# Four-layer graph neural network over 6250 nodes and 106250 edges

A Trainium2 kernel in raw Bass, and a series of changes to it. Each change is traced through the code, then its result is given.

Each of the four layers has an edge pass and a node phase. An edge pass gathers node rows for groups of 512 edges, forms messages on V and A, and has PE multiply them by a selection matrix into PSUM banks 0 to 3, from which the sums are added into `acc`. A node phase cuts the 49 node tiles into 13 blocks of up to four and deals them out to several `Stream` objects, each with its own PSUM banks, buffers and counters, while a small list scheduler fixes the order in which their steps are emitted to the engines. Engines and DMAs are ordered by explicit semaphore waits: a `Counter` holds the value its semaphore will reach, `enter` makes an engine wait for the previous block's compute marks, and `rows_are_out` waits for stores counted by `out`, 16 per DMA.

## The inputs

The reference program's inputs, by name, type and shape:

~~~text
x: float32 [6250, 128]
src: int32 [106250]
dst: int32 [106250]
edge_attr_3: float32 [106250, 3]
edge_attr_64: float32 [106250, 64]
edge_weight: float32 [106250]
L0_gnn_virt_h: float32 [1, 128]
L0_gnn_virt_edge_index: int32 [2, 1]
L0_gnn_Wq: float32 [128, 128]
L0_gnn_bq: float32 [128]
L0_gnn_Wk: float32 [128, 128]
L0_gnn_bk: float32 [128]
L0_gnn_Wv: float32 [128, 128]
L0_gnn_bv: float32 [128]
L1_gnn_W1n: float32 [128, 128]
L1_gnn_b1n: float32 [128]
L1_gnn_W2n: float32 [128, 128]
L1_gnn_b2n: float32 [128]
L1_gnn_W1e: float32 [64, 128]
L1_gnn_b1e: float32 [128]
L1_gnn_W2e: float32 [128, 128]
L1_gnn_b2e: float32 [128]
L1_gnn_gin_eps: float32 []
L1_gnn_rms_w: float32 [128]
L2_gnn_W_up0: float32 [32, 32]
L2_gnn_W_up1: float32 [32, 32]
L2_gnn_mlp_w0: float32 [8, 64]
L2_gnn_mlp_b0: float32 [64]
L2_gnn_mlp_w1: float32 [64, 64]
L2_gnn_mlp_b1: float32 [64]
L2_gnn_mlp_w2: float32 [64, 128]
L2_gnn_mlp_b2: float32 [128]
L2_gnn_W_out0: float32 [64, 32]
L2_gnn_W_out1: float32 [64, 32]
L3_gnn_W_src: float32 [128, 128]
L3_gnn_b_src: float32 [128]
L3_gnn_W_dst: float32 [128, 128]
L3_gnn_b_dst: float32 [128]
L3_gnn_W_v: float32 [128, 128]
L3_gnn_b_v: float32 [128]
~~~

## The kernel

This version passes the check below. Parts that the changes do not touch are left out, as marked.

~~~python
import itertools
from contextlib import ExitStack
import concourse.bass as bass
from concourse import mybir
P = 128
N_NODES = 6250
N_EDGES = 106250
D = 128
BLOCK = 4
STREAMS = 4
X_TILES = 12
N_TILES = -(-N_NODES // P)
GROUP = 4
N_GROUPS = -(-N_EDGES // (P * GROUP))
N_CHUNKS = GROUP * N_GROUPS
USED = -(-N_EDGES // P)
ROUND = 10
SPAN = 5
CHUNK_TILES = -(-N_CHUNKS // P)
CHUNKS_PAD = CHUNK_TILES * P
ROWS = (N_TILES + 1) * P
N_BLOCKS = -(-N_TILES // BLOCK)
LONG_ROUND = 16
LEAD0, LEAD2 = 7, 6
FULL_TILES = N_NODES // P
REST = N_NODES - FULL_TILES * P
HEADS0, HDIM0 = 8, 16
ED = 64
MUL, NB, RH = 32, 8, 64
SQ3 = 3.0 ** 0.5
AVG = 16.0
FAR = 1 << 20
STEP = 2.0 ** 106
LOW = -3.0e38
LN_EPS = 1e-5
RMS_EPS = 1.1920929e-07
# ... lines 37 to 39 left out
ALU = mybir.AluOpType
ACT = mybir.ActivationFunctionType
AX = mybir.AxisListType
DVE_ENGINE = mybir.EngineType.DVE
PE_ENGINE = mybir.EngineType.PE
SP_ENGINE = mybir.EngineType.SP
ACT_ENGINE = mybir.EngineType.Activation
ds = bass.ds
HAND_OVER = 0.15
A_NODE = "destinations are numbers of nodes"
W0 = D + HEADS0 + 1
W2 = 2 * D
W = 2 * D
class Counter:
    def __init__(self, sem, by=1, base=0):
        self.sem, self.by, self.base, self.at, self.per, self.round = sem, by, base, 0, 0, 0
    def did(self, instruction):
        instruction.then_inc(self.sem, self.by)
        self.at += self.by
        return self, self.at
def wait(engine, *marks):
    last = {}
    for counter, at in marks:
        last[counter] = max(at, last.get(counter, 0))
    for counter, at in last.items():
        engine.wait_ge(counter.sem, counter.round * counter.per + (counter.base + at))
class Phase(ExitStack):
# ... lines 67 to 69 left out
    def sb(self, name, shape, dt=F32):
        return self.enter_context(self.nc.sbuf_tensor(f"{self.tag}_{name}", shape, dt))
    def sem(self, name):
        self.sems.append(self.nc.alloc_semaphore(f"{self.tag}_{name}"))
        return self.sems[-1]
# ... lines 75 to 84 left out
    def at(self, k):
        return self.u % k
    def turn(self, k):
        return self.i * (self.per_round // k) + self.u // k
    def upto(self, k):
        return self.i * self.per_round + (self.u + k + 1)
# ... lines 91 to 106 left out
def build(nc, a):
    PE, V, A, G, SP = nc.tensor, nc.vector, nc.scalar, nc.gpsimd, nc.sync
    ENGINES = (PE, V, A, G, SP)
    earlier, cleared = [], Counter(nc.alloc_semaphore("cleared"))
    root = ExitStack()
    def dram(name, shape, dt=F32):
        return nc.dram_tensor(name, shape, dt).ap()
# ... lines 114 to 124 left out
    def by_tile(table):
        return table.rearrange("(t p) d -> p t d", p=P)
    def carry(engine, sem):
        engine.sem_inc(sem, 1)
    def sb(ctx, name, shape, dt=F32):
        return ctx.enter_context(nc.sbuf_tensor(name, shape, dt))
# ... lines 131 to 147 left out
    banks = root.enter_context(nc.psum_tensor("banks", [P, 8, 512], F32))
    bank = [banks[:, i, :] for i in range(8)]
    def summed_tiles(half, tiles):
        return acc[:, half, tiles.start * P:tiles.stop * P].rearrange("p (t d) -> p t d", d=P)
    def summed_tile(half, tile):
        return acc[:, half, tile * P:(tile + 1) * P]
    def vec_row(v):
        return v.rearrange("(a n) -> a n", a=1).to_broadcast([P, v.shape[0]])
    def vec_col(v):
        return v.rearrange("(n a) -> n a", a=1)
    def counters(ctx):
        return lambda name, by=1: Counter(ctx.sem(name), by)
    own_made, w_qkv, b_qkv = [], w_sdv, b_sdv
    def tables(ctx, closing, loaded_x, loaded_kv, loaded_b, loaded_q, made_ident, cleared_x):
        make = counters(ctx)
        pe, v, act, g = make("pe"), make("v"), make("act"), make("g")
# ... lines 164 to 169 left out
        def load_x(engine, n):
            lo = n * X_TILES
            engine.dma_start(x[:, lo:lo + X_TILES, :], a["x"][lo * P:(lo + X_TILES) * P, :]
                             .rearrange("(t p) d -> p t d", p=P)).then_inc(loaded_x[n], 16)
        def load_w(n, name, sem):
            A.dma_start(w_qkv[:, n * D:(n + 1) * D], a[f"L0_gnn_W{name}"]).then_inc(sem, 16)
# ... lines 176 to 182 left out
        load_b(2, "q", loaded_q)
        G.memset(x[:, FULL_TILES:, :], 0.0).then_inc(cleared_x, 1)
        load_x(SP, 0)
        load_x(SP, 1)
# ... lines 187 to 190 left out
        load_x(SP, 3)
        SP.wait_ge(cleared_x, 1)
        SP.dma_start(x[0:REST, FULL_TILES, :], a["x"][FULL_TILES * P:N_NODES, :]).then_inc(loaded_x[-1], 16)
        wait(SP, m_base)
        with nc.allow_non_contiguous_dma(reason="one destination of each chunk, once"):
# ... lines 196 to 204 left out
        G.affine_select(out=ident[:], in_=ident[:], compare_op=ALU.not_equal, fill=1.0,
                        base=0, pattern=[[-1, P]], channel_multiplier=1).then_inc(made_ident, 1)
        cleared = [g.did(G.memset(to[:], 0.0)) for to in (w_up, w_out)]
        cleared.append(g.did(G.memset(acc[:], 0.0)))
# ... lines 209 to 227 left out
        for n, (lo, (of, to, end, ready)) in enumerate(itertools.product((0, GROUP), turned)):
            hi = min(lo + GROUP, CHUNK_TILES)
            to_bank = bank[6 + n % 2]
            yield PE, 0.14 * (hi - lo)
            PE.wait_ge(made_ident, 1)
            wait(PE, ready, *copied[n - 2:n - 1])
            for q in range(lo, hi):
# ... lines 235 to 256 left out
                               .rearrange("(q p) e -> p q e", p=P), reset[:]))
        closing += [(d_out, d_out.at), base_in, *copied, *cleared]
    def sliced(t, k):
        return t[:, 0:k.size]
    class Stream:
        def __init__(self, ctx, number, n_streams):
            self.ctx, self.number = ctx, number
            self.pe, self.v, self.act, self.g = (Counter(ctx.sem(f"{n}{number}")) for n in ("pe", "v", "act", "g"))
            self.out = Counter(ctx.sem(f"out{number}"), 16)
            self.small = self.sb("small", [P, 5, BLOCK])
            self.stats = self.sb("stats", [P, BLOCK, 6])
            self.mean_var = self.sb("mean_var", [P, BLOCK, 2])
            self.n_banks = 2 if n_streams <= STREAMS else 1
            self.bank = [bank[self.n_banks * number + n % self.n_banks] for n in range(2)]
        def sb(self, name, shape, dt=F32):
            return self.ctx.sb(f"{name}{self.number}", shape, dt)
        def start(self, block):
            self.first = block * BLOCK
            self.size = min(BLOCK, N_TILES - self.first)
            self.own = slice(self.first, self.first + self.size)
            self.last_block = [(c, c.at) for c in (self.pe, self.v, self.act, self.g) if c.at]
            self.last_out = [(self.out, self.out.at)] if self.out.at else []
            self.entered = []
        def enter(self, engine):
            if engine not in self.entered:
                self.entered.append(engine)
                wait(engine, *self.last_block)
        def rows_are_out(self, engine):
            wait(engine, *self.last_out)
        def flat(self, n):
            return self.bank[n][:, 0:self.size * P]
        def wide(self, n):
            return self.flat(n).rearrange("p (t d) -> p t d", d=P)
        def transpose(self, of, to, n, ready=()):
            yield PE, 0.14 * self.size
            self.enter(PE)
# ... lines 293 to 300 left out
        def project(self, pairs, n, ready):
# ... lines 302 to 307 left out
            return self.pe.did(m)
        def inverse_root(self, of, factor, eps, ready):
            col, root_of = (self.small[:, n, 0:self.size] for n in (0, 1))
            yield A, 0.25
# ... lines 312 to 317 left out
        def layernorm(self, z, to, ready):
# ... lines 319 to 336 left out
            return m
        def project2(self, xt, ready, w, bias, to):
            done = []
            for j in range(0, self.size, 2):
                n = min(2, self.size - j)
                ps = self.bank[1 - j // 2 % 2]
                yield PE, 0.45 * n
                wait(PE, *(ready if j < 2 * self.n_banks else done[-1:]))
                for k in range(n):
                    m = PE.matmul(ps[:, k * 2 * D:(k + 1) * 2 * D], xt(j + k), w, start=True, stop=True)
                m = self.pe.did(m)
                yield V, 0.35 * n
                if j == 0:
                    self.enter(V)
                    self.rows_are_out(V)
                wait(V, m)
                done.append(self.v.did(V.tensor_tensor(to[:, j:j + n, :], ps[:, 0:n * 2 * D].rearrange("p (t d) -> p t d", t=n),
                                                       tiles_of(bias, n), ALU.add)))
            return done
    def node_phase(tag, make, n_streams=STREAMS, also=None, begin=0.0, late=None, also_begin=0.0):
        with Phase(nc, tag, earlier) as ctx:
            def blocks(k, steps):
                for b in range(k.number, N_BLOCKS, n_streams):
                    k.start(b)
                    yield from steps()
            def age(s):
                return chained[s].first if chained[s] else -1
            streams = [Stream(ctx, s, n_streams) for s in range(n_streams)]
            chained = [None] * bool(also) + streams
            closing = []
            chains = ([also(ctx, closing)] if also else []) + [blocks(k, make(k)) for k in streams]
            upcoming = [next(chain) for chain in chains]
            chain_free, engine_free = [also_begin] * bool(also) + [begin] * n_streams, {e: 0.0 for e in ENGINES}
            while any(upcoming):
                at, _, s = min((max(chain_free[s], engine_free[step[0]]), age(s), s)
                               for s, step in enumerate(upcoming) if step)
                engine, weight = upcoming[s]
                engine_free[engine] = at + weight
                chain_free[s] = at + weight + HAND_OVER
                upcoming[s] = next(chains[s], None)
            if late:
                for e in (PE, V):
                    wait(e, *[(c, c.at) for k in streams for c in (k.pe, k.v, k.act)])
                late(ctx)
            for k in streams:
                for e in ENGINES:
                    wait(e, *[(c, c.at) for c in (k.pe, k.v, k.act, k.g, k.out) if c.at])
            for e in ENGINES:
                wait(e, *closing)
            ctx.end()
    def spread(col, width=D):
        return col.unsqueeze(2).to_broadcast([P, col.shape[1], width])
    def tiles_of(row, n):
        return row.unsqueeze(1).to_broadcast([P, n, row.shape[1]])
    def project_own(ctx, w, bias, table):
        pe, v, out = Counter(ctx.sem("pe_own")), Counter(ctx.sem("v_own")), Counter(ctx.sem("out_own"), 16)
        done = []
        for b in range(N_BLOCKS):
            own = slice(b * BLOCK, min((b + 1) * BLOCK, N_TILES))
            n = own.stop - own.start
            to = bank[b % 6][:, 0:n * P]
            if b >= 6:
                wait(PE, done[b - 6])
            for j in range(n):
                m = PE.matmul(to[:, j * P:(j + 1) * P], xt[:, own.start + j, :], w, start=True, stop=True)
            m = pe.did(m)
            wait(V, m)
            done.append(v.did(V.tensor_tensor(xt[:, own, :], to.rearrange("p (t d) -> p t d", t=n), tiles_of(bias, n), ALU.add)))
            wait(SP, done[-1])
            out.did(SP.dma_start(by_tile(table)[:, own, :], xt[:, own, :]))
        for e in (PE, V):
            wait(e, done[-1])
        return [done[-1], (out, out.at)]
    def project0():
        loaded_x = [nc.alloc_semaphore(f"loaded_x{n}") for n in range(FULL_TILES // X_TILES + 1)]
        loaded_kv, loaded_b, loaded_q, made_ident, cleared_x = (
            nc.alloc_semaphore(n) for n in ("loaded_kv", "loaded_b", "loaded_q", "made_ident", "cleared_x"))
        def make(k):
            kv = k.sb("kv", [P, BLOCK, 2 * D])
            def steps():
                yield PE, 0.1
                if k.first == 0:
                    PE.wait_ge(made_ident, 1)
                    PE.wait_ge(loaded_kv, 32)
                for n in range(k.first // X_TILES, (k.first + k.size - 1) // X_TILES + 1):
                    PE.wait_ge(loaded_x[n], 16)
                if k.first == 0:
                    yield V, 0.1
                    V.wait_ge(loaded_b, 32)
                ready = yield from k.transpose(lambda j: x[:, k.first + j, :], xt[:, k.own, :], 0)
                done = yield from k.project2(lambda j: xt[:, k.first + j, :], [ready], w_qkv[:, 0:2 * D], b_qkv[:, 0:2 * D], kv)
                yield SP, 0.4
                wait(SP, *done)
                k.out.did(SP.dma_start(by_tile(kv_t)[:, k.own, :], sliced(kv, k)))
            return steps
        def queries(ctx):
            for e in (PE, V):
                e.wait_ge(loaded_q, 32)
            own_made.append(project_own(ctx, w_qkv[:, 2 * D:], b_qkv[:, 2 * D:], q_t))
        node_phase("proj0", make, 6, lambda ctx, closing: tables(ctx, closing, loaded_x, loaded_kv, loaded_b, loaded_q, made_ident, cleared_x),
                   late=queries, also_begin=8.0)
    def after0():
        per_node, normed = [], []
        def sums_by_node(ctx, closing):
            make = counters(ctx)
            pe, v, act = make("pe_z"), make("v_z"), make("act_z")
            turned = bank[7][:, 0:N_TILES * (HEADS0 + 1)].rearrange("p (t h) -> p t h", h=HEADS0 + 1)
            zs, zi = (ctx.sb(n, [P, N_TILES, HEADS0]) for n in ("zs", "zi"))
            deg, root_of = (ctx.sb(n, [P, N_TILES]) for n in ("deg", "root_of"))
# ... lines 446 to 462 left out
            closing.append(m)
        def make(k):
            z, t1 = k.sb("z", [P, BLOCK, D]), k.sb("t1", [P, BLOCK, D + 1])
            def by_head(t):
                return t.rearrange("p t (h c) -> p t h c", h=HEADS0)
            def steps():
                yield PE, 0.3 * k.size
                k.enter(PE)
                for j in range(k.size):
                    m = PE.transpose(k.bank[0][:, j * P:(j + 1) * P], summed_tile(0, k.first + j), ident[:])
                m = k.pe.did(m)
                yield V, 0.7
                k.enter(V)
                wait(V, m, per_node[1])
                m = k.v.did(V.tensor_tensor(by_head(sliced(z, k)), by_head(k.wide(0)),
                                            per_node[0][:, k.own, :].unsqueeze(3).to_broadcast([P, k.size, HEADS0, HDIM0]),
                                            ALU.mult))
                yield G, 1.4
                k.enter(G)
                wait(G, m)
                m = k.g.did(G.tensor_tensor(sliced(z, k), sliced(z, k), x[:, k.own, :], ALU.add))
                m = yield from k.layernorm(z, lambda j: x[:, k.first + j, :], [m])
                yield G, 1.4
                k.rows_are_out(G)
                wait(G, m)
                m = k.g.did(G.tensor_tensor(t1[:, 0:k.size, 1:], x[:, k.own, :], tiles_of(b2e[:], k.size), ALU.add))
                yield V, 0.2
                k.rows_are_out(V)
                wait(V, normed[0])
                k.v.did(V.tensor_copy(t1[:, 0:k.size, 0:1], inv_root_deg[:, k.own].unsqueeze(2)))
                yield A, 0.4 * k.size
                wait(A, m, normed[0])
                for j in range(k.size):
                    m = k.act.did(A.activation(t1[:, j, 1:], t1[:, j, 1:], ACT.Copy,
                                               scale=inv_root_deg[:, k.first + j:k.first + j + 1]))
                yield SP, 0.4
                wait(SP, m, (k.v, k.v.at))
                k.out.did(SP.dma_start(by_tile(x1_t)[:, k.own, :], sliced(t1, k)))
            return steps
        node_phase("after0", make, 7, sums_by_node)
    def after1():
        def make(k):
            h, ht, z, xb, sq = (k.sb(n, [P, BLOCK, D]) for n in ("h", "ht", "z", "xb", "sq"))
            t2 = k.sb("t2", [P, BLOCK, D])
            def steps():
                yield G, 1.4
                k.enter(G)
                mxb = k.g.did(G.tensor_tensor(sliced(xb, k), x[:, k.own, :], tiles_of(b2n[:], k.size), ALU.add))
                yield G, 1.4
                mxe = k.g.did(G.tensor_scalar(sliced(sq, k), x[:, k.own, :], eps1[:], None, ALU.mult))
                yield PE, 0.5 * k.size
                k.enter(PE)
                for j in range(k.size):
                    to = k.bank[0][:, j * P:(j + 1) * P]
                    PE.matmul(to, summed_tile(0, k.first + j), ident[:], start=True, stop=False)
                    m = PE.matmul(to, summed_tile(1, k.first + j), w2e[:], start=False, stop=True)
                m = k.pe.did(m)
                yield V, 0.2 * k.size
                k.enter(V)
                wait(V, m, mxe)
                for j in range(k.size):
                    m = k.v.did(V.scalar_tensor_tensor(out=z[:, j, :], in0=k.wide(0)[:, j, :],
                                                       scalar=inv_root_deg[:, k.first + j:k.first + j + 1],
                                                       in1=sq[:, j, :], op0=ALU.mult, op1=ALU.add))
                ready = yield from k.transpose(lambda j: z[:, j, :], ht, 0, [m])
                yield PE, 1.0
                wait(PE, ready)
                m = k.pe.did(PE.matmul(k.flat(1), w1n[:], sliced(ht, k).rearrange("p t d -> p (t d)"),
                                       start=True, stop=True))
                yield A, 0.7
                wait(A, m)
                m = k.act.did(A.activation(sliced(h, k).rearrange("p t d -> p (t d)"), k.flat(1), ACT.Relu,
                                           bias=b1n[:]))
                m = yield from k.project([(h, w2n[:])], 0, [m])
                yield V, 0.7
                wait(V, m, mxb)
                m = k.v.did(V.tensor_tensor(sliced(z, k), k.wide(0), sliced(xb, k), ALU.add))
                yield G, 1.4
                wait(G, m)
                mg = k.g.did(G.tensor_tensor(sliced(xb, k), sliced(z, k), tiles_of(rms_w[:], k.size), ALU.mult))
                yield A, 0.7
                wait(A, m)
                m = k.act.did(A.activation(sliced(sq, k), sliced(z, k), ACT.Square))
                yield V, 0.7
                wait(V, m)
                m = k.v.did(V.tensor_reduce(k.small[:, 2, 0:k.size], sliced(sq, k), AX.X, ALU.add))
                m = yield from k.inverse_root(k.small[:, 2, 0:k.size], 1.0 / D, rms_eps, [m])
                yield V, 1.2
                wait(V, m, mg)
                for j in range(k.size):
                    m = k.v.did(V.scalar_tensor_tensor(out=z[:, j, :], in0=xb[:, j, :], scalar=k.small[:, 0, j:j + 1],
                                                       in1=x[:, k.first + j, :], op0=ALU.mult, op1=ALU.add))
                m = yield from k.layernorm(z, lambda j: x[:, k.first + j, :], [m])
                ready = yield from k.transpose(lambda j: x[:, k.first + j, :], ht, 1, [m])
                m = yield from k.project([(ht, w_up[:])], 0, [ready])
                k.rows_are_out(A)
                yield A, 0.7
                wait(A, m)
                m = k.act.did(A.activation(sliced(t2, k), k.wide(0), ACT.Copy))
                yield SP, 0.4
                wait(SP, m)
                k.out.did(SP.dma_start(by_tile(up_t)[:, k.own, :], sliced(t2, k)))
            return steps
        node_phase("after1", make, 6)
    def after2():
        def make(k):
            z = k.sb("z", [P, BLOCK, D])
            t3 = k.sb("t3", [P, BLOCK, 2 * D])
            w_sv, b_sv = w_sdv[:, 0:2 * D], b_sdv[:, 0:2 * D]
            def steps():
                yield PE, 0.5 * k.size
                k.enter(PE)
                for j in range(k.size):
                    to = k.bank[0][:, j * P:(j + 1) * P]
                    PE.matmul(to, summed_tile(0, k.first + j), w_out[:, 0, :], start=True, stop=False)
                    m = PE.matmul(to, summed_tile(1, k.first + j), w_out[:, 1, :], start=False, stop=True)
                m = k.pe.did(m)
                yield G, 1.2
                k.enter(G)
                wait(G, m)
                k.g.did(G.memset(acc[:, :, k.own.start * P:k.own.stop * P], 0.0))
                yield V, 0.7
                k.enter(V)
                wait(V, m)
                m = k.v.did(V.tensor_tensor(sliced(z, k), k.wide(0), x[:, k.own, :], ALU.add))
                m = yield from k.layernorm(z, lambda j: x[:, k.first + j, :], [m])
                ready = yield from k.transpose(lambda j: x[:, k.first + j, :], xt[:, k.own, :], 1, [m])
                done = yield from k.project2(lambda j: xt[:, k.first + j, :], [ready], w_sv, b_sv, t3)
                yield SP, 0.4
                wait(SP, *done)
                k.out.did(SP.dma_start(by_tile(fsv_t)[:, k.own, :], sliced(t3, k)))
            return steps
        node_phase("after2", make, 6, late=lambda ctx: own_made.append(
            project_own(ctx, w_sdv[:, 2 * D:], b_sdv[:, 2 * D:], fdst_t)))
    def after3():
        inverted, minus, DIRECT = [], [], 3
        def inverses(ctx, closing):
            make = counters(ctx)
            v, act = make("v_i"), make("act_i")
            tiny = ctx.sb("tiny", [P, 1])
            m_tiny = v.did(V.memset(tiny[:], 1e-5))
            minus.append(ctx.sb("minus", [P, P]))
            minus.append(v.did(V.tensor_scalar(minus[0][:], ident[:], -1.0, None, ALU.mult)))
            blocks = [slice(b * BLOCK, min((b + 1) * BLOCK, N_TILES)) for b in range(DIRECT, N_BLOCKS)]
            yield A, 0.65 * len(blocks)
            wait(A, m_tiny)
            ready = [act.did(A.activation(xt[:, own, :], summed_tiles(0, own), ACT.Ln, bias=tiny[:])) for own in blocks]
            yield A, 0.65 * len(blocks)
            for own, m in zip(blocks, ready):
                wait(A, m)
                inverted.append(act.did(A.activation(xt[:, own, :], xt[:, own, :], ACT.Exp, scale=-1.0)))
            closing.append(minus[1])
        def make(k):
            z, y = (k.sb(n, [P, BLOCK, D]) for n in ("z", "y"))
            def steps():
                if k.first < DIRECT * BLOCK:
                    yield V, 3.9
                    k.enter(V)
                    m = k.v.did(V.tensor_scalar(sliced(z, k), summed_tiles(0, k.own), -1.0, -1e-30, ALU.mult, ALU.add))
                    wait(V, m)
                    m = k.v.did(V.reciprocal(sliced(z, k), sliced(z, k)))
                else:
                    yield V, 1.5
                    k.enter(V)
                    n = k.first // BLOCK - DIRECT
                    wait(V, inverted[n])
                    m = k.v.did(V.scalar_tensor_tensor(out=sliced(z, k), in0=summed_tiles(0, k.own), scalar=1e-30,
                                                       in1=xt[:, k.own, :], op0=ALU.add, op1=ALU.mult))
                    wait(V, m)
                    m = k.v.did(V.scalar_tensor_tensor(out=sliced(z, k), in0=sliced(z, k), scalar=2.0, in1=xt[:, k.own, :],
                                                       op0=ALU.subtract, op1=ALU.mult))
                yield G, 1.4
                k.enter(G)
                wait(G, m)
                m = k.g.did(G.tensor_tensor(sliced(z, k), sliced(z, k), summed_tiles(1, k.own), ALU.mult))
                yield PE, 0.5 * k.size
                k.enter(PE)
                wait(PE, m, minus[1])
                for j in range(k.size):
                    to = k.bank[0][:, j * P:(j + 1) * P]
                    PE.matmul(to, z[:, j, :], minus[0][:], start=True, stop=False)
                    m = PE.matmul(to, ident[:], x[:, k.first + j, :], start=False, stop=True)
                m = k.pe.did(m)
                m = yield from k.layernorm(k.wide(0), lambda j: y[:, j, :], [m])
                yield SP, 0.4
                wait(SP, m)
                whole = min(k.size, FULL_TILES - k.first)
                if whole:
                    k.out.did(SP.dma_start(a["out"][k.first * P:(k.first + whole) * P, :]
                                           .rearrange("(t p) d -> p t d", p=P), y[:, 0:whole, :]))
                if whole < k.size:
                    k.out.did(SP.dma_start(a["out"][FULL_TILES * P:N_NODES, :], y[0:REST, whole, :]))
            return steps
        node_phase("after3", make, 6, inverses)
    def edges_of(g, i):
        return P if not isinstance(g.n, int) else min(P, max(0, N_EDGES - (g.n * GROUP + i) * P))
    class EdgePass:
        def __init__(self, ctx, table, width, slots=ROUND, fixed=(), sels=SPAN, own=0, cleared=False,
                     per_round=ROUND, sel=None, rows=None):
            self.ctx, self.sb, self.sem, self.table = ctx, ctx.sb, ctx.sem, table
            self.slots, self.sels, self.width, self.per_round = slots, sels, width, per_round
            self.half = per_round // 2
            self.rounds = (2 * ROUND // per_round, N_GROUPS // per_round)
# ... lines 666 to 678 left out
            for to, of in fixed:
                SP.dma_start(to, of).then_inc(self.s_load, 16)
            self.loads = 16 * len(fixed)
            self.cleared = cleared
# ... lines 683 to 687 left out
        def indices(self, g):
# ... lines 689 to 696 left out
            SP.dma_start(self.index[:, other * half:(other + 1) * half],
                         src_c[:, ds((g.n + self.half) * GROUP, half)]).then_inc(self.s_index[other], 16)
        def gather(self, g, s_free, s_ahead=None, lead=0):
            self.indices(g)
            u = g.at(self.slots)
            h = g.u // self.half % 2
            from_ring = g.old(self.from_ring)
            if g.u % self.half == 0 and from_ring:
                G.wait_ge(self.s_index[h], (g.turn(self.per_round) - self.rounds[0] + 1 + h) * 16)
            if g.old(self.slots):
                G.wait_ge(s_free, g.upto(-self.slots))
            if s_ahead is not None and g.old(lead):
                G.wait_ge(s_ahead, g.upto(-lead))
            carry(G, self.s_carry)
            for i in range(GROUP):
                at = (g.u % self.per_round) * GROUP + i
                n = edges_of(g, i)
                if not n:
                    continue
                index = self.index[0:n, at:at + 1] if from_ring else src_c[0:n, g.n * GROUP + i:g.n * GROUP + i + 1]
                G.indirect_dma_start(out=self.rows[0:n, u, i, 0:self.width], out_offset=None, in_=self.table,
                                     in_offset=bass.IndirectOffsetOnAxis(ap=index, axis=0)
                                     ).then_inc(self.s_rows[u], 16)
        def row(self, g):
            return self.rows[:, g.at(self.slots)]
# ... lines 722 to 726 left out
        def summed(self, engine, g, k):
            engine.wait_ge(self.s_sums[-1], g.upto(k))
# ... lines 729 to 756 left out
        def place(self, g, i):
            return 2 * g.r2 + i // 2, i % 2 * W
        def scatter(self, g, parts):
            for i in range(GROUP):
                n_bank, col = self.place(g, i)
                if i % 2 == 0 and g.old(2):
                    PE.wait_ge(self.s_added[i + 1], g.upto(-2))
                for k, rows in enumerate(parts(i)):
                    m = PE.matmul(bank[n_bank][0:rows.shape[1], col + k * P:col + (k + 1) * P], rows,
                                  self.place_of_sel(g)[:, i, :], start=True, stop=True)
                if i % 2:
                    m.then_inc(self.s_sums[i // 2], 1)
        def add(self, i, s_scaled=None):
            def stage(g):
                if i == 0:
# ... lines 772 to 806 left out
    def edges0():
        with Phase(nc, "e0", earlier) as ctx:
            ps = EdgePass(ctx, kv_t, 2 * D, cleared=True)
            B_Q, B_S = (4, 5), (6, 7)
# ... lines 811 to 815 left out
                ps.sem(n) for n in ("q", "prod", "dots", "clip", "score", "msg", "ones"))
            near = ps.sb("near", [P, SPAN, GROUP, P], BF16)
            QS = SPAN
            apart, sel_t = ps.sb("apart", [P, GROUP, P]), ps.sb("sel_t", [P, 2, GROUP, P])
            q_rows = ps.sb("q_rows", [P, QS, GROUP, D])
            s_q_rows = [ps.sem(f"q_rows{u}") for u in range(QS)]
            s_near, s_kept = [ps.sem(f"near{u}") for u in range(SPAN)], [ps.sem(f"kept{u}") for u in range(2)]
            s_t, s_apart = ps.sem("t"), ps.sem("apart")
            distance, at_zero = ps.selector()
            V.memset(banks[:, 0:4, :], 0.0).then_inc(ones, 1)
            V.memset(msg[:, :, :, W0 - 1], 1.0).then_inc(ones, 1)
            PE.wait_ge(ones, 2)
            def gather(g):
                ps.gather(g, s_msg, s_q, LEAD0)
                if g.old(SPAN):
                    SP.wait_ge(s_apart, g.upto(-SPAN))
                SP.dma_start(near[:, g.at(SPAN)].rearrange("p i e -> p (i e)"),
                             near_d[ds(g.n, 1), :].to_broadcast([P, GROUP * P])).then_inc(s_near[g.at(SPAN)], 16)
            def load_queries(g):
                bases = ps.bases(g, SP_ENGINE)
                if not g.old(1):
# ... lines 837 to 841 left out
            def turn(g):
# ... lines 843 to 847 left out
                if g.old(2):
                    A.wait_ge(s_q, g.upto(-2))
                    A.wait_ge(s_kept[g.r2], g.turn(2) * 16)
                A.activation(sel_t[:, g.r2], apart[:], ACT.Relu, bias=ones_col[:], scale=-1.0).then_inc(s_t, 1)
            def keep(g):
                SP.wait_ge(s_t, g.upto(0))
# ... lines 854 to 877 left out
            def score(g):
                V.wait_ge(s_dots, g.upto(0))
                if g.old(2):
                    V.wait_ge(s_score, g.upto(-2))
                V.tensor_scalar(clip[:, g.r2, :], dots[:], -20.0, 20.0, ALU.max, ALU.min).then_inc(s_clip, 1)
                A.wait_ge(s_clip, g.upto(0))
                if g.old(SPAN):
                    ps.summed(A, g, -SPAN)
                of = clip[:, g.r2, :].rearrange("p (i h) -> p i h", i=GROUP)
                A.activation(msg[:, g.at(SPAN), :, D:D + HEADS0], of, ACT.Exp, scale=0.25)
                if g.old(2):
                    A.wait_ge(s_msg, g.upto(-2))
                A.activation(scores(g), of, ACT.Exp, scale=0.25).then_inc(s_score, 1)
            def scores(g):
                return bank[B_S[g.r2]][:, 0:GROUP * HEADS0].rearrange("p (i h) -> p i h", i=GROUP)
            def message(g):
                V.wait_ge(s_score, g.upto(0))
                V.tensor_tensor(msg[:, g.at(SPAN), :, 0:D].rearrange("p i (h c) -> p i h c", c=HDIM0),
                                ps.row(g)[:, :, D:2 * D].rearrange("p i (h c) -> p i h c", c=HDIM0),
                                scores(g).unsqueeze(3).to_broadcast([P, GROUP, HEADS0, HDIM0]),
                                ALU.mult).then_inc(s_msg, 1)
            def sums(g):
                PE.wait_ge(s_msg, g.upto(0))
                PE.wait_ge(ps.s_sel, g.upto(0))
                ps.scatter(g, lambda i: [msg[:, g.at(SPAN), i, 0:D], msg[:, g.at(SPAN), i, D:]])
            raw = ps.sb("raw", [P, 2, MUL])
            later = [(w_sdv[:, n * D:(n + 1) * D], a[f"W_{name}_t"]) for n, name in enumerate(("src", "v", "dst"))]
            later += [(b_sdv[:, n * D:(n + 1) * D], vec_row(a[f"L3_gnn_b_{name}"])) for n, name in enumerate(("src", "v", "dst"))]
            loads = [(w2e[:], a["L1_gnn_W2e"]), (w1n[:], a["L1_gnn_W1n"]), (w2n[:], a["L1_gnn_W2n"]),
                      (b2e[:], vec_row(a["L1_gnn_b2e"])), (b2n[:], vec_row(a["L1_gnn_b2n"])),
                      (rms_w[:], vec_row(a["L1_gnn_rms_w"])), (b1n[:], vec_col(a["L1_gnn_b1n"])),
                      (eps1[:], a["gin_eps"].to_broadcast([P, 1])), (w_up[0:MUL, 0:MUL], a["L2_gnn_W_up0"])]
            loads += [(w_up[MUL + c:P:3, MUL + MUL * c:2 * MUL + MUL * c], a["L2_gnn_W_up1"]) for c in range(3)]
            loads += [(raw[rows, half, :], a[f"L2_gnn_W_{of}"]) for rows, half, of in (
# ... lines 912 to 916 left out
            def load_weights(g):
                if isinstance(g.n, int):
                    for n, (to, of) in enumerate(loads[2 * g.n:2 * g.n + 2], 2 * g.n):
                        if n == first_later:
                            wait(SP, *own_made[0])
                        SP.dma_start(to, of).then_inc(s_w, 16)
            def make_weights(g):
                if not isinstance(g.n, int) or g.n != ROUND + 2:
                    return
                V.wait_ge(s_w, 16 * len(loads))
                V.tensor_scalar(w_up[:], w_up[:], MUL ** -0.5, None, ALU.mult).then_inc(s_made, 1)
                V.tensor_scalar(eps1[:], eps1[:], 1.0, None, ALU.add).then_inc(s_made, 1)
                scale = (2 * MUL) ** -0.5 / AVG
                V.tensor_scalar(w_out[0:2 * MUL, 0, 0:MUL], raw[0:2 * MUL, 0, :], scale, None, ALU.mult).then_inc(s_made, 1)
                for c, (lo, half) in enumerate(((2 * MUL, 0), (0, 1), (2 * MUL, 1))):
                    for row, factor in ((lo, scale * SQ3), (lo + MUL, scale)):
                        V.tensor_scalar(w_out[row:row + MUL, half, MUL + c:P:3], raw[row:row + MUL, half, :], factor,
                                        None, ALU.mult).then_inc(s_made, 1)
            ps.run([(0, gather), (1, load_queries), (2, queries_to_edges), (5, sums), (6, ps.add(0)), (4, message),
                    (6, ps.add(1)), (3, products), (6, ps.add(2)), (3, dot), (6, ps.add(3)), (3, score),
# ... lines 937 to 939 left out
    def edges1():
        with Phase(nc, "e1", earlier) as ctx:
            w1 = ctx.sb("w1", [ED + 1, D])
            ATTRS = 5
# ... lines 944 to 953 left out
            B_H, B_IOTA = (4, 5), 7
            V.memset(attr, 1.0).then_inc(ones, 1)
            for e in (PE, SP):
                e.wait_ge(ones, 1)
            V.tensor_copy(bank[B_IOTA][:, 0:P], node_iota[:]).then_inc(ones, 1)
            V.wait_ge(ones, 2)
            def select(g):
                ps.select(g, bank[B_IOTA][:, 0:P])
            def gather(g):
                ps.gather(g, ps.s_sums[-1])
# ... lines 964 to 984 left out
            def sums(g):
                PE.wait_ge(s_relu, g.upto(0))
                PE.wait_ge(ps.s_sel, g.upto(0))
                ps.scatter(g, lambda i: [ps.row(g)[:, i, 1 + k * D:1 + (k + 1) * D] for k in range(2)])
# ... lines 989 to 994 left out
            def radial(g):
# ... lines 996 to 1000 left out
                if q:
                    wait(V, (pe, pe.at), (act, act.at), (v, v.at), (d_emb, d_emb.at))
                V.wait_ge(s_floats, 16 * (q + 1))
                m = v.did(V.tensor_tensor(squares, part, part, ALU.mult))
# ... lines 1005 to 1009 left out
                m = act.did(A.activation(norm, norm, ACT.Sqrt))
                wait(A, mc, *([(d_emb, d_emb.at)] if q else []))
                for j in range(NB):
                    me = act.did(A.activation(emb[:, j, :], clipped, ACT.Square, scale=float(1 - NB),
# ... lines 1014 to 1027 left out
                me = v.did(V.tensor_tensor(emb, emb, inside.unsqueeze(1).to_broadcast([P, NB, P]), ALU.mult))
                wait(A, mt, *([(d_rhat, d_rhat.at)] if q else []))
                mr = act.did(A.activation(rhat[:].rearrange("p e c -> p c e"),
                                          bank[6][:, 0:3 * P].rearrange("p (c e) -> p c e", c=3), ACT.Copy))
# ... lines 1032 to 1045 left out
    def edges2():
        with Phase(nc, "e2", earlier) as ctx:
# ... lines 1048 to 1067 left out
            MSGS = 4
            EMBS = 2
# ... lines 1070 to 1076 left out
            B_H, B_W = (4, 5), (6, 7)
            distance, at_zero = ps.selector(in_place=True)
            V.memset(h2[RH:RH + 1, :, :], 1.0).then_inc(ones, 1)
            PE.wait_ge(ones, 1)
            def gather(g):
                ps.gather(g, s_msg, s_w, LEAD2)
# ... lines 1083 to 1133 left out
            def message(g):
                return msg[:, g.at(MSGS)]
# ... lines 1136 to 1173 left out
    def edges3():
        with Phase(nc, "e3", earlier) as ctx:
            ps = EdgePass(ctx, fsv_t, 2 * D, sels=2, cleared=True)
            EDGES = GROUP * P
# ... lines 1178 to 1189 left out
            B_A, B_D = (4, 5), (6, 7)
            distance, at_zero = ps.selector()
            V.memset(top[:, SPAN - 1, :], LOW)
            V.memset(resets[:, :, EDGES:], 0.0).then_inc(start, 1)
            V.tensor_scalar(minus[:], ident[:], -1.0, None, ALU.mult).then_inc(start, 1)
            for e in (V, A, PE):
                e.wait_ge(start, 2)
            def gather(g):
                if g.old(SPAN):
                    SP.wait_ge(s_a, g.upto(-SPAN))
                SP.dma_start(sel_t[:, g.at(SPAN)].rearrange("p i e -> p (i e)"),
                             sel_d[ds(g.n, 1), :, :].rearrange("g p e -> (g p) e")).then_inc(s_t[g.at(SPAN)], 16)
                ps.gather(g, ps.s_sums[-1])
            def load_far(g):
# ... lines 1204 to 1208 left out
                for i in range(GROUP):
                    SP.dma_start(far[:, g.r2, i, :], fdst_t[ds(bases[i], P), :]).then_inc(s_far[g.r2], 16)
            def load_resets(g):
                if g.old(2):
# ... lines 1213 to 1256 left out
            def shrinks(g):
                A.wait_ge(s_top, g.upto(0))
                if g.old(1):
                    A.wait_ge(s_shrink, g.upto(-1))
                A.activation(rise[:], top_before(g), ACT.Relu, bias=top[:, g.at(SPAN), 0:1], scale=-1.0).then_inc(s_rise, 1)
                A.wait_ge(s_rise, g.upto(0))
                if g.old(2):
                    A.wait_ge(s_scaled, g.upto(-2))
                A.activation(shrink[:, g.r2:g.r2 + 1], rise[:], ACT.Exp, scale=-1.0).then_inc(s_shrink, 1)
            def scaled(g):
                bases = ps.bases(g, ACT_ENGINE)
# ... lines 1268 to 1270 left out
                to = acc[:, :, ds(bases[0], 1)]
                A.activation(to, to, ACT.Copy, scale=shrink[:, g.r2:g.r2 + 1]).then_inc(s_scaled, 1)
            def below_top(g):
                PE.wait_ge(s_top, g.upto(0))
# ... lines 1275 to 1283 left out
            def exps(g):
                A.wait_ge(s_d, g.upto(0))
                A.activation(ps.row(g)[:, :, 0:D], quad(B_D[g.r2]), ACT.Exp)
                A.activation(bank[B_D[g.r2]], bank[B_D[g.r2]], ACT.Exp).then_inc(s_exp, 1)
            def message(g):
                V.wait_ge(s_exp, g.upto(0))
                values = ps.row(g)[:, :, D:2 * D]
                V.tensor_tensor(values, values, quad(B_D[g.r2]), ALU.mult).then_inc(s_msg, 1)
# ... lines 1292 to 1310 left out
_WEIGHTS = ["L0_gnn_Wq", "L0_gnn_bq", "L0_gnn_Wk", "L0_gnn_bk", "L0_gnn_Wv", "L0_gnn_bv",
# ... lines 1312 to 1315 left out
def kernel(**inputs):
# ... lines 1317 to 1341 left out
    aps = {name: nc.dram_tensor(f"in_{name}", v.shape, _mybir.dt.from_np(v.dtype), kind="ExternalInput").ap()
           for name, v in arrays.items()}
    aps["out"] = nc.dram_tensor("out_x", (N_NODES, D), F32, kind="ExternalOutput").ap()
# ... lines 1345 to 1348 left out
~~~

## The check

Each version is built for the chip and then run in the instruction-level simulator with its race detector on. The run must end, and the outputs must be finite and agree with the reference within bounds. A version can fail by a data race (a PSUM bank conflict among them), a semaphore race, a deadlock, NaN or inf, wrong values, a read of memory that it has not written, or a refusal by the build. The simulator fills memory that was never written with NaN and refuses most reads of bytes that still belong to an earlier tile.

## Change 1, to the kernel above

~~~diff
--- before.py
+++ after.py
@@ -47,7 +47,8 @@
 ds = bass.ds
 HAND_OVER = 0.15
 A_NODE = "destinations are numbers of nodes"
-W0 = D + HEADS0 + 1
+ZS = HEADS0 + 1
+W0 = ZS + D
 W2 = 2 * D
 W = 2 * D
 class Counter:
@@ -822,9 +823,8 @@
             s_near, s_kept = [ps.sem(f"near{u}") for u in range(SPAN)], [ps.sem(f"kept{u}") for u in range(2)]
             s_t, s_apart = ps.sem("t"), ps.sem("apart")
             distance, at_zero = ps.selector()
-            V.memset(banks[:, 0:4, :], 0.0).then_inc(ones, 1)
-            V.memset(msg[:, :, :, W0 - 1], 1.0).then_inc(ones, 1)
-            PE.wait_ge(ones, 2)
+            V.memset(msg[:, :, :, HEADS0], 1.0).then_inc(ones, 1)
+            PE.wait_ge(ones, 1)
             def gather(g):
                 ps.gather(g, s_msg, s_q, LEAD0)
                 if g.old(SPAN):
@@ -884,7 +884,7 @@
                 if g.old(SPAN):
                     ps.summed(A, g, -SPAN)
                 of = clip[:, g.r2, :].rearrange("p (i h) -> p i h", i=GROUP)
-                A.activation(msg[:, g.at(SPAN), :, D:D + HEADS0], of, ACT.Exp, scale=0.25)
+                A.activation(msg[:, g.at(SPAN), :, 0:HEADS0], of, ACT.Exp, scale=0.25)
                 if g.old(2):
                     A.wait_ge(s_msg, g.upto(-2))
                 A.activation(scores(g), of, ACT.Exp, scale=0.25).then_inc(s_score, 1)
@@ -892,14 +892,14 @@
                 return bank[B_S[g.r2]][:, 0:GROUP * HEADS0].rearrange("p (i h) -> p i h", i=GROUP)
             def message(g):
                 V.wait_ge(s_score, g.upto(0))
-                V.tensor_tensor(msg[:, g.at(SPAN), :, 0:D].rearrange("p i (h c) -> p i h c", c=HDIM0),
+                V.tensor_tensor(msg[:, g.at(SPAN), :, ZS:].rearrange("p i (h c) -> p i h c", c=HDIM0),
                                 ps.row(g)[:, :, D:2 * D].rearrange("p i (h c) -> p i h c", c=HDIM0),
                                 scores(g).unsqueeze(3).to_broadcast([P, GROUP, HEADS0, HDIM0]),
                                 ALU.mult).then_inc(s_msg, 1)
             def sums(g):
                 PE.wait_ge(s_msg, g.upto(0))
                 PE.wait_ge(ps.s_sel, g.upto(0))
-                ps.scatter(g, lambda i: [msg[:, g.at(SPAN), i, 0:D], msg[:, g.at(SPAN), i, D:]])
+                ps.scatter(g, lambda i: [msg[:, g.at(SPAN), i, ZS:], msg[:, g.at(SPAN), i, 0:D]])
             raw = ps.sb("raw", [P, 2, MUL])
             later = [(w_sdv[:, n * D:(n + 1) * D], a[f"W_{name}_t"]) for n, name in enumerate(("src", "v", "dst"))]
             later += [(b_sdv[:, n * D:(n + 1) * D], vec_row(a[f"L3_gnn_b_{name}"])) for n, name in enumerate(("src", "v", "dst"))]
~~~

The change puts the scores and the constant one ahead of the messages in `msg`, passes columns `0:D` as the second part of `scatter`, and drops the memset of banks 0 to 3. Two things are to be checked: whether every bank element that `ps.add` reads has been written by a matmul, and whether no later reader of `acc` depends on partitions past `HEADS0` in its second half.

`scatter` runs for all four `i`, and `place` gives bank `2 * g.r2 + i // 2` and column `i % 2 * W`, with `W` = 256. Now `msg[..., ZS:]` is 137 - 9 = 128 columns wide and `msg[..., 0:D]` is 128. Each matmul therefore covers 128 partitions, at columns 0, 128, 256 and 384 of a bank. Every element of banks 0 to 3 comes from a matmul. The second part mixes scores, the one and 119 message columns; A raises `s_score` after the scores, `message` waits for it, and `sums` waits for `s_msg`. The remaining memset meets `PE.wait_ge(ones, 1)`.

In the second half of `acc`, rows 0 to 7 keep the score sums and row 8 the count; rows 9 to 127 hold finite sums. `after0` transposes `summed_tile(0, ...)`, and `turned` has `HEADS0 + 1` = 9 columns per tile, room for nine rows. `edges1` scatters 128-wide parts into both halves, where layer 0 had already left 128 and nine rows of sums, so trusting `acc` to be zero would have given wrong values already.

Verdict: it passes the check.

Result: the version passed the check.

## Change 2, to the kernel above

~~~diff
--- before.py
+++ after.py
@@ -263,6 +263,7 @@
             self.ctx, self.number = ctx, number
             self.pe, self.v, self.act, self.g = (Counter(ctx.sem(f"{n}{number}")) for n in ("pe", "v", "act", "g"))
             self.out = Counter(ctx.sem(f"out{number}"), 16)
+            self.places = 1
             self.small = self.sb("small", [P, 5, BLOCK])
             self.stats = self.sb("stats", [P, BLOCK, 6])
             self.mean_var = self.sb("mean_var", [P, BLOCK, 2])
@@ -275,7 +276,8 @@
             self.size = min(BLOCK, N_TILES - self.first)
             self.own = slice(self.first, self.first + self.size)
             self.last_block = [(c, c.at) for c in (self.pe, self.v, self.act, self.g) if c.at]
-            self.last_out = [(self.out, self.out.at)] if self.out.at else []
+            out = self.out.at - 16 * (self.places - 1)
+            self.last_out = [(self.out, out)] if out > 0 else []
             self.entered = []
         def enter(self, engine):
             if engine not in self.entered:
@@ -412,8 +414,10 @@
         loaded_kv, loaded_b, loaded_q, made_ident, cleared_x = (
             nc.alloc_semaphore(n) for n in ("loaded_kv", "loaded_b", "loaded_q", "made_ident", "cleared_x"))
         def make(k):
-            kv = k.sb("kv", [P, BLOCK, 2 * D])
+            places = k.sb("kv", [P, 2, BLOCK, 2 * D])
+            k.places = 2
             def steps():
+                kv = places[:, k.out.at // 16 % 2]
                 yield PE, 0.1
                 if k.first == 0:
                     PE.wait_ge(made_ident, 1)
@@ -433,7 +437,7 @@
             for e in (PE, V):
                 e.wait_ge(loaded_q, 32)
             own_made.append(project_own(ctx, w_qkv[:, 2 * D:], b_qkv[:, 2 * D:], q_t))
-        node_phase("proj0", make, 6, lambda ctx, closing: tables(ctx, closing, loaded_x, loaded_kv, loaded_b, loaded_q, made_ident, cleared_x),
+        node_phase("proj0", make, 3, lambda ctx, closing: tables(ctx, closing, loaded_x, loaded_kv, loaded_b, loaded_q, made_ident, cleared_x),
                    late=queries, also_begin=8.0)
     def after0():
         per_node, normed = [], []
~~~

The change runs `proj0` on three streams instead of six, gives each stream two alternating places for `kv`, and shortens the wait in `rows_are_out` by one store. Two things are to be checked: whether `out` reaching 16 less than `out.at` means that the store from the place about to be rewritten has finished, and whether `project2` finds both of a stream's banks drained before its matmuls write them.

Stream 1 takes blocks 1, 4, 7 and 10, and `k.out.at // 16 % 2` gives them places 0, 1, 0 and 1. At block 4 `out.at` is 16, `out` is 0 and `last_out` is empty. SP issues that block's store after `wait(SP, *done)`, which concerns V only, so block 1's store may still be running. At block 7 `out.at` is 32 and V waits for 16 on `out1`.

Both stores add to `out1`, one per DMA engine. The Trainium skill's page on DMA says that two transfers in flight on one semaphore can fill each other's count. Eight engines done with both stores make 16 while eight still read place 0 for block 1, and V overwrites it. Streams 0 and 2 share this fault at blocks 6 and 8; stream 1 gets ahead, since block 0 costs stream 0 `yield V, 0.1` and its transposes are ready at 0.5 against 0.35.

The banks hold: `enter(PE)` waits for the previous block's adds, and `ready` marks the copy from bank 0 into `xt`. The wait for 16 is a semaphore race.

Verdict: it fails with a semaphore race.

Result: the version failed with a semaphore race.

~~~text
SemaphoreRace: DVE (I-299) waits for semaphore $120 proj0_out1 >= 16, which can be met by SP (I-137) (incremented it to 16) and also by SP (I-241) (incremented it to 32): on hardware the wait may pass after either.
~~~

## Change 3, to the kernel above

~~~diff
--- before.py
+++ after.py
@@ -263,6 +263,7 @@
             self.ctx, self.number = ctx, number
             self.pe, self.v, self.act, self.g = (Counter(ctx.sem(f"{n}{number}")) for n in ("pe", "v", "act", "g"))
             self.out = Counter(ctx.sem(f"out{number}"), 16)
+            self.places = 1
             self.small = self.sb("small", [P, 5, BLOCK])
             self.stats = self.sb("stats", [P, BLOCK, 6])
             self.mean_var = self.sb("mean_var", [P, BLOCK, 2])
@@ -412,8 +413,10 @@
         loaded_kv, loaded_b, loaded_q, made_ident, cleared_x = (
             nc.alloc_semaphore(n) for n in ("loaded_kv", "loaded_b", "loaded_q", "made_ident", "cleared_x"))
         def make(k):
-            kv = k.sb("kv", [P, BLOCK, 2 * D])
+            places = k.sb("kv", [P, 2, BLOCK, 2 * D])
+            k.places = 2
             def steps():
+                kv = places[:, k.out.at // 16 % 2]
                 yield PE, 0.1
                 if k.first == 0:
                     PE.wait_ge(made_ident, 1)
@@ -433,7 +436,7 @@
             for e in (PE, V):
                 e.wait_ge(loaded_q, 32)
             own_made.append(project_own(ctx, w_qkv[:, 2 * D:], b_qkv[:, 2 * D:], q_t))
-        node_phase("proj0", make, 6, lambda ctx, closing: tables(ctx, closing, loaded_x, loaded_kv, loaded_b, loaded_q, made_ident, cleared_x),
+        node_phase("proj0", make, 3, lambda ctx, closing: tables(ctx, closing, loaded_x, loaded_kv, loaded_b, loaded_q, made_ident, cleared_x),
                    late=queries, also_begin=8.0)
     def after0():
         per_node, normed = [], []
~~~

The change runs `proj0` on three streams instead of six and alternates each stream's `kv` between two places, leaving `last_out` as it was. Two things are to be checked: whether the wait in `rows_are_out` covers every store that still reads the place V writes next, and whether `project2`, with two banks per stream, may start its second pair of tiles after waiting for `ready` alone.

Stream 0 takes blocks 0, 3, 6, 9 and 12, which use places 0, 1, 0, 1, 0. `start` sets `last_out` to the full `out.at`: 16 at block 3, 32 at block 6, 48 at block 9. Each store adds 16 in all, so the awaited value needs every increment of every store issued so far. V waits at `j == 0`, before the block's first write into `kv`, and the stream's next store is issued only after V's adds through `wait(SP, *done)`. Only one store of a stream can be unfinished at a time, and none reads either of its places when V writes them.

With three streams `n_banks` is 2, and a stream owns banks `2 * number` and the one after it, 0 to 5 in total. `project2` sends `j` = 0 to `bank[1]` and `j` = 2 to `bank[0]`. `bank[1]` was last read by the previous block's add, which `enter(PE)` in `transpose` waits for through `last_block`. `bank[0]` holds this block's transposes; `ready` marks their copy into `xt`, which PE needs anyway. Both writes find drained banks.

Verdict: it passes the check.

Result: the version passed the check.

## Change 4, on top of change 3

~~~diff
--- before.py
+++ after.py
@@ -276,7 +276,8 @@
             self.size = min(BLOCK, N_TILES - self.first)
             self.own = slice(self.first, self.first + self.size)
             self.last_block = [(c, c.at) for c in (self.pe, self.v, self.act, self.g) if c.at]
-            self.last_out = [(self.out, self.out.at)] if self.out.at else []
+            out = self.out.at - 16 * (self.places - 1)
+            self.last_out = [(self.out, out)] if out > 0 else []
             self.entered = []
         def enter(self, engine):
             if engine not in self.entered:
@@ -436,7 +437,7 @@
             for e in (PE, V):
                 e.wait_ge(loaded_q, 32)
             own_made.append(project_own(ctx, w_qkv[:, 2 * D:], b_qkv[:, 2 * D:], q_t))
-        node_phase("proj0", make, 3, lambda ctx, closing: tables(ctx, closing, loaded_x, loaded_kv, loaded_b, loaded_q, made_ident, cleared_x),
+        node_phase("proj0", make, 6, lambda ctx, closing: tables(ctx, closing, loaded_x, loaded_kv, loaded_b, loaded_q, made_ident, cleared_x),
                    late=queries, also_begin=8.0)
     def after0():
         per_node, normed = [], []
~~~

The change returns `proj0` to six streams with two `kv` places each, and makes `last_out` leave the newest store out of the wait. Two things are to be checked: whether six double-sized `kv` buffers fit in SBUF beside the other tensors of the phase, and whether 16 on `out0` means that block 0's store has finished when block 12 rewrites its place.

One `kv` place is 4 * 256 * 4 = 4096 bytes per partition, so six streams with two places take 48 KiB. The 49 node tiles, at 512 bytes each, take 24.5 KiB in each of `x` and `xt`; `acc` has `N_TILES + 1` = 50 tiles in each of its two halves and takes 50 KiB. These large tensors come to 147 KiB, below the 208 KiB that the Trainium skill's SBUF page calls usable.

Stream 0 takes blocks 0, 6 and 12; every other stream takes two. Block 6 starts with `out.at` = 16, so `out` is 0 and `last_out` is empty. Its store from place 1 follows `wait(SP, *done)`, marks of V alone, and nothing makes it wait for block 0's store. Block 12 starts with `out.at` = 32, returns to place 0, and V waits for 16 on `out0`.

Both stores raise `out0`, each DMA engine adding one per store as its share lands. Eight engines done with both give 16 while the other eight still read place 0 for block 0. V then writes tile 48's rows into the first slot of that place. The value 16 does not identify block 0's store, a semaphore race that can corrupt the stored rows on a chip too.

Verdict: it fails with a semaphore race.

Result: the version failed with a semaphore race.

~~~text
SemaphoreRace: DVE (I-429) waits for semaphore $115 proj0_out0 >= 16, which can be met by SP (I-146) (incremented it to 16) and also by SP (I-295) (incremented it to 32): on hardware the wait may pass after either.
~~~

## Change 5, on top of change 1

~~~diff
--- before.py
+++ after.py
@@ -20,6 +20,7 @@
 CHUNKS_PAD = CHUNK_TILES * P
 ROWS = (N_TILES + 1) * P
 N_BLOCKS = -(-N_TILES // BLOCK)
+SHORT_FIRST = [N_BLOCKS - 1, *range(N_BLOCKS - 1)]
 LONG_ROUND = 16
 LEAD0, LEAD2 = 7, 6
 FULL_TILES = N_NODES // P
@@ -354,14 +355,14 @@
                 done.append(self.v.did(V.tensor_tensor(to[:, j:j + n, :], ps[:, 0:n * 2 * D].rearrange("p (t d) -> p t d", t=n),
                                                        tiles_of(bias, n), ALU.add)))
             return done
-    def node_phase(tag, make, n_streams=STREAMS, also=None, begin=0.0, late=None, also_begin=0.0):
+    def node_phase(tag, make, n_streams=STREAMS, also=None, begin=0.0, late=None, also_begin=0.0, order=range(N_BLOCKS)):
         with Phase(nc, tag, earlier) as ctx:
             def blocks(k, steps):
-                for b in range(k.number, N_BLOCKS, n_streams):
+                for b in order[k.number::n_streams]:
                     k.start(b)
                     yield from steps()
             def age(s):
-                return chained[s].first if chained[s] else -1
+                return order.index(chained[s].first // BLOCK) if chained[s] else -1
             streams = [Stream(ctx, s, n_streams) for s in range(n_streams)]
             chained = [None] * bool(also) + streams
             closing = []
@@ -564,7 +565,7 @@
                 wait(SP, m)
                 k.out.did(SP.dma_start(by_tile(up_t)[:, k.own, :], sliced(t2, k)))
             return steps
-        node_phase("after1", make, 6)
+        node_phase("after1", make, 6, order=SHORT_FIRST)
     def after2():
         def make(k):
             z = k.sb("z", [P, BLOCK, D])
@@ -594,9 +595,9 @@
                 k.out.did(SP.dma_start(by_tile(fsv_t)[:, k.own, :], sliced(t3, k)))
             return steps
         node_phase("after2", make, 6, late=lambda ctx: own_made.append(
-            project_own(ctx, w_sdv[:, 2 * D:], b_sdv[:, 2 * D:], fdst_t)))
+            project_own(ctx, w_sdv[:, 2 * D:], b_sdv[:, 2 * D:], fdst_t)), order=SHORT_FIRST)
     def after3():
-        inverted, minus, DIRECT = [], [], 3
+        inverted, minus, direct = {}, [], SHORT_FIRST[:4]
         def inverses(ctx, closing):
             make = counters(ctx)
             v, act = make("v_i"), make("act_i")
@@ -604,38 +605,43 @@
             m_tiny = v.did(V.memset(tiny[:], 1e-5))
             minus.append(ctx.sb("minus", [P, P]))
             minus.append(v.did(V.tensor_scalar(minus[0][:], ident[:], -1.0, None, ALU.mult)))
-            blocks = [slice(b * BLOCK, min((b + 1) * BLOCK, N_TILES)) for b in range(DIRECT, N_BLOCKS)]
+            blocks = [slice(b * BLOCK, min((b + 1) * BLOCK, N_TILES)) for b in SHORT_FIRST if b not in direct]
             yield A, 0.65 * len(blocks)
             wait(A, m_tiny)
             ready = [act.did(A.activation(xt[:, own, :], summed_tiles(0, own), ACT.Ln, bias=tiny[:])) for own in blocks]
             yield A, 0.65 * len(blocks)
             for own, m in zip(blocks, ready):
                 wait(A, m)
-                inverted.append(act.did(A.activation(xt[:, own, :], xt[:, own, :], ACT.Exp, scale=-1.0)))
+                inverted[own.start] = act.did(A.activation(xt[:, own, :], xt[:, own, :], ACT.Exp, scale=-1.0))
             closing.append(minus[1])
         def make(k):
             z, y = (k.sb(n, [P, BLOCK, D]) for n in ("z", "y"))
             def steps():
-                if k.first < DIRECT * BLOCK:
-                    yield V, 3.9
+                if k.first // BLOCK in direct:
+                    yield V, 0.97 * k.size
                     k.enter(V)
                     m = k.v.did(V.tensor_scalar(sliced(z, k), summed_tiles(0, k.own), -1.0, -1e-30, ALU.mult, ALU.add))
                     wait(V, m)
                     m = k.v.did(V.reciprocal(sliced(z, k), sliced(z, k)))
+                    yield G, 1.4
+                    k.enter(G)
+                    wait(G, m)
+                    m = k.g.did(G.tensor_tensor(sliced(z, k), sliced(z, k), summed_tiles(1, k.own), ALU.mult))
                 else:
-                    yield V, 1.5
+                    yield V, 0.7
                     k.enter(V)
-                    n = k.first // BLOCK - DIRECT
-                    wait(V, inverted[n])
+                    wait(V, inverted[k.first])
                     m = k.v.did(V.scalar_tensor_tensor(out=sliced(z, k), in0=summed_tiles(0, k.own), scalar=1e-30,
                                                        in1=xt[:, k.own, :], op0=ALU.add, op1=ALU.mult))
-                    wait(V, m)
-                    m = k.v.did(V.scalar_tensor_tensor(out=sliced(z, k), in0=sliced(z, k), scalar=2.0, in1=xt[:, k.own, :],
+                    yield G, 1.4
+                    k.enter(G)
+                    k.rows_are_out(G)
+                    wait(G, inverted[k.first])
+                    mg = k.g.did(G.tensor_tensor(sliced(y, k), xt[:, k.own, :], summed_tiles(1, k.own), ALU.mult))
+                    yield V, 0.7
+                    wait(V, m, mg)
+                    m = k.v.did(V.scalar_tensor_tensor(out=sliced(z, k), in0=sliced(z, k), scalar=2.0, in1=sliced(y, k),
                                                        op0=ALU.subtract, op1=ALU.mult))
-                yield G, 1.4
-                k.enter(G)
-                wait(G, m)
-                m = k.g.did(G.tensor_tensor(sliced(z, k), sliced(z, k), summed_tiles(1, k.own), ALU.mult))
                 yield PE, 0.5 * k.size
                 k.enter(PE)
                 wait(PE, m, minus[1])
@@ -654,7 +660,7 @@
                 if whole < k.size:
                     k.out.did(SP.dma_start(a["out"][FULL_TILES * P:N_NODES, :], y[0:REST, whole, :]))
             return steps
-        node_phase("after3", make, 6, inverses)
+        node_phase("after3", make, 6, inverses, order=SHORT_FIRST)
     def edges_of(g, i):
         return P if not isinstance(g.n, int) else min(P, max(0, N_EDGES - (g.n * GROUP + i) * P))
     class EdgePass:
~~~

The change processes the one-tile block first in `after1`, `after2` and `after3`, and in `after3` lets G multiply `xt` by the second sums into `y` before V's last step. Two things are to be checked: whether `inverted[k.first]` is set before any block's steps look it up, and whether `y` is free of the previous block's store when G writes it and intact until V reads it.

`SHORT_FIRST` is 12, 0, 1, ..., 11, so streams 0 to 5 open with blocks 12, 0, 1, 2, 3 and 4, the first four `direct`. Blocks 3 to 11 look up `inverted[k.first]`, and `inverses` fills exactly those nine keys. Its A steps weigh 0.65 * 9 = 5.85; the second is ready at 5.85 + 0.15 = 6.0 and wins ties by age -1, so only a short A step begun earlier can delay it. Block 3's first V step stands behind those of blocks 12, 0, 1 and 2, all ready at 0.0 with lower ages: 0.97 + 3 * 3.88 = 12.61. The keys exist by then, and blocks 4 to 11 have higher ages still.

Each block makes one store from `y`: block 12 has `whole` = 0, the rest `whole` = 4. `last_out` holds the full `out.at`, so `k.rows_are_out(G)` waits for all earlier stores before G writes `y`; streams 4 and 5 have none in their first block. V reads `y` after `wait(V, m, mg)`. `layernorm` writes `y` next, from PE's sum, which PE makes after waiting for V's mark.

Verdict: it passes the check.

Result: the version passed the check.

## Change 6, to the kernel above

~~~diff
--- before.py
+++ after.py
@@ -263,6 +263,7 @@
             self.ctx, self.number = ctx, number
             self.pe, self.v, self.act, self.g = (Counter(ctx.sem(f"{n}{number}")) for n in ("pe", "v", "act", "g"))
             self.out = Counter(ctx.sem(f"out{number}"), 16)
+            self.places = 1
             self.small = self.sb("small", [P, 5, BLOCK])
             self.stats = self.sb("stats", [P, BLOCK, 6])
             self.mean_var = self.sb("mean_var", [P, BLOCK, 2])
@@ -275,7 +276,8 @@
             self.size = min(BLOCK, N_TILES - self.first)
             self.own = slice(self.first, self.first + self.size)
             self.last_block = [(c, c.at) for c in (self.pe, self.v, self.act, self.g) if c.at]
-            self.last_out = [(self.out, self.out.at)] if self.out.at else []
+            out = self.out.at - 16 * (self.places - 1)
+            self.last_out = [(self.out, out)] if out > 0 else []
             self.entered = []
         def enter(self, engine):
             if engine not in self.entered:
@@ -433,7 +435,7 @@
             for e in (PE, V):
                 e.wait_ge(loaded_q, 32)
             own_made.append(project_own(ctx, w_qkv[:, 2 * D:], b_qkv[:, 2 * D:], q_t))
-        node_phase("proj0", make, 6, lambda ctx, closing: tables(ctx, closing, loaded_x, loaded_kv, loaded_b, loaded_q, made_ident, cleared_x),
+        node_phase("proj0", make, 3, lambda ctx, closing: tables(ctx, closing, loaded_x, loaded_kv, loaded_b, loaded_q, made_ident, cleared_x),
                    late=queries, also_begin=8.0)
     def after0():
         per_node, normed = [], []
~~~

The change runs `proj0` on three streams instead of six and lets `start` subtract `16 * (places - 1)` from the awaited store count, with `places` equal to 1 everywhere. Two things are to be checked: whether `rows_are_out` still waits for the last store out of the single `kv`, and whether `project2`, now with two banks per stream, writes each bank only after its earlier contents were read.

`places` is set to 1 in `Stream` and no line of the diff sets it otherwise, so `out` equals `out.at` - 16 * 0. The test `out > 0` selects the same cases as `out.at` being nonzero. Stream 0 takes blocks 0, 3, 6, 9 and 12 and awaits 16, 32, 48 and 64 from the second on, each the sum of all stores issued. V waits at `j == 0` ahead of its first add, and SP stores only after `wait(SP, *done)`, so the one `kv` is never rewritten while a store reads it.

Three streams give `n_banks` = 2 and banks 0 to 5. The condition `j < 2 * self.n_banks` holds for `j` = 0 and 2, so both pairs wait for `ready`. The first pair goes to `bank[1]`, last read by the previous block's add; `enter(PE)` waits for that add's count in `last_block`. The second goes to `bank[0]`, which this block's transposes filled. `ready` marks their copy to `xt`, so the bank has been read. No PSUM contents are lost.

Verdict: it passes the check.

Result: the version passed the check.
